# A change to a kernel

A Trainium2 kernel in Tile for eight cores. Each change is traced through the code before it is run; then its result is given, and at the end why.

## The inputs

From the reference program:

~~~python
kernel_name = 'mk_cond_resid_d1_seqx_r2_7f8ea8'
_drawn_inputs = setup_float32
def setup_float32(seed: int=0):
    np.random.seed(seed)
    _w = jnp.asarray
    def _rec_inputs():
        import jax
        import jax.numpy as jnp
        _rk = jax.random.key(0)
        x = -5.722e-05 + 0.9998 * jax.random.normal(jax.random.fold_in(_rk, 1), (2, 2048, 512), jnp.float32)
        _lenS = 2048 - jax.random.randint(jax.random.fold_in(_rk, 7), (2,), 0, max(1, 2048 // 4) + 1, jnp.int32)
        _lenS2 = 2048 - jax.random.randint(jax.random.fold_in(_rk, 8), (2,), 0, max(1, 2048 // 4) + 1, jnp.int32)
        cond_1024 = -0.0142567 + 1.00875 * jax.random.normal(jax.random.fold_in(_rk, 11), (2, 512), jnp.float32)
        return (x, cond_1024)
    x, cond_1024 = _rec_inputs()
    def _L0_cond_setup():
        import jax, jax.numpy as jnp
        import numpy as np
        MODEL_DIM = 512
        NUM_HEADS = 16
        HEAD_DIM = MODEL_DIM // NUM_HEADS
        BATCH = 16
        KEY_LEN = 2048
        key = jax.random.key(0)
        ks = jax.random.split(key, 10)
        u = lambda k, shape: jax.random.uniform(k, shape, jnp.float32, -0.5, 0.5)
        return {'hidden_states': jax.random.normal(ks[0], (BATCH, 1, MODEL_DIM), jnp.float32), 'key_value_states': jax.random.normal(ks[1], (BATCH, KEY_LEN, MODEL_DIM), jnp.float32), 'Wq': u(ks[2], (MODEL_DIM, MODEL_DIM)), 'bq': u(ks[3], (MODEL_DIM,)), 'Wk': u(ks[4], (MODEL_DIM, MODEL_DIM)), 'bk': u(ks[5], (MODEL_DIM,)), 'Wv': u(ks[6], (MODEL_DIM, MODEL_DIM)), 'bv': u(ks[7], (MODEL_DIM,)), 'Wo': u(ks[8], (MODEL_DIM, MODEL_DIM)), 'bo': u(ks[9], (MODEL_DIM,))}
    _L0_cond_all = _L0_cond_setup()
    _L0_cond_in = {k: v for k, v in _L0_cond_all.items() if k in ('Wq', 'bq', 'Wk', 'bk', 'Wv', 'bv', 'Wo', 'bo')}
    del _L0_cond_all
    return {'x': x, 'cond_1024': cond_1024, 'L0_cond_Wq': _L0_cond_in['Wq'], 'L0_cond_bq': _L0_cond_in['bq'], 'L0_cond_Wk': _L0_cond_in['Wk'], 'L0_cond_bk': _L0_cond_in['bk'], 'L0_cond_Wv': _L0_cond_in['Wv'], 'L0_cond_bv': _L0_cond_in['bv'], 'L0_cond_Wo': _L0_cond_in['Wo'], 'L0_cond_bo': _L0_cond_in['bo']}
def setup_float32(seed=0):
    import zlib
    import numpy as np
    out = dict(_drawn_inputs(seed))
    spreads = {}
    factors = {'L0_cond_bo': 5.945}
    for name, (base, spread) in spreads.items():
        noise = np.random.default_rng([zlib.crc32(name.encode()), seed]).standard_normal(out[name].shape)
        drawn = base * np.exp(spread * noise) if base else spread * noise
        out[name] = jnp.asarray(drawn.astype(out[name].dtype))
    for name, factor in factors.items():
        out[name] = (out[name] * factor).astype(out[name].dtype)
    return out
def setup_inputs():
    return {k: jnp.asarray(v).astype(jnp.bfloat16) for k, v in setup_float32(0).items()}
~~~

## The kernel

This version passes the check below.

~~~python
import concourse.bass as bass
from concourse import mybir
from concourse.libnrt import (
    PhysicalAddress,
    get_dma_mask_from_physical,
    logical_to_physical_core_id,
)
BF = mybir.dt.bfloat16
F32 = mybir.dt.float32
ALU = mybir.AluOpType
ACTF = mybir.ActivationFunctionType
ENG = mybir.EngineType
PIECES = [(0, 1), (1, 2), (2, 4)]
ORDER = [
    (0, 0), (1, 0), (4, 0), (0, 1), (2, 0), (1, 1), (5, 0), (3, 0), (4, 1), (6, 0), (5, 1),
    (7, 0), (2, 1), (0, 2), (1, 2), (3, 1), (4, 2), (6, 1), (5, 2), (7, 1),
    (2, 2), (3, 2), (6, 2), (7, 2),
]
def input_shard_spec():
    q = ("core_b", "hbm")
    return {
        "x": ("core_a", q, None),
        "cond_1024": ("core_a", None),
        "L0_cond_Wq": (q, None),
        "L0_cond_bq": (q,),
        "L0_cond_Wk": (q, None),
        "L0_cond_bk": (q,),
    }
def to_rank0(arm, r=None):
    base = arm.logical - arm.logical % 8
    src = arm.pa.phys if r is None else logical_to_physical_core_id(base + r, arm.node_id_4)
    phys = logical_to_physical_core_id(base, arm.node_id_4)
    mask = get_dma_mask_from_physical(src, phys)
    pa = PhysicalAddress.from_phys(phys, node_id=arm.node_id_4)
    return pa.pnc, arm.pa.rid, mask
def kernel(tc, ins, outs):
    nc = tc.nc
    out = outs[0]
    x, cond = ins["x"], ins["cond_1024"]
    Wq, bq = ins["L0_cond_Wq"], ins["L0_cond_bq"]
    Wk, bk = ins["L0_cond_Wk"], ins["L0_cond_bk"]
    Wv, bv = ins["L0_cond_Wv"], ins["L0_cond_bv"]
    Wo, bo = ins["L0_cond_Wo"], ins["L0_cond_bo"]
    P = 128
    scale = float(1.0 / (32.0 ** 0.5))
    groups = [list(range(8))]
    ov = out.rearrange("b (s p j) o -> p (b s) j o", p=P, j=4)
    with (
        tc.sbuf_pool(name="sb", bufs=1) as sb,
        tc.psum_pool(name="pt", bufs=2) as pt,
        tc.psum_pool(name="ps", bufs=1) as ps,
        tc.psum_pool(name="pv", bufs=1) as pv,
        tc.psum_pool(name="po", bufs=2) as po,
    ):
        pid = nc.vector.partition_id()
        def tl(shape, name, dt=BF):
            return sb.tile(shape, dt, name=name)
        cond_s, wq_s, wk_s = tl([P, 512], "cond_s"), tl([P, 512], "wq_s"), tl([P, 512], "wk_s")
        bq_s, bk_s = tl([P, 1], "bq_s"), tl([P, 1], "bk_s")
        bo_s, bv_s = tl([1, 512], "bo_s"), tl([P, 4], "bv_s")
        x_s = [tl([P, 1, 512], "x_s0"), tl([P, 1, 512], "x_s1"), tl([P, 2, 512], "x_s2")]
        xr = [x_s[0][:, 0], x_s[1][:, 0], x_s[2][:, 0], x_s[2][:, 1]]
        wv_s = [tl([P, 2, 512], f"wv_s{h}") for h in range(2)]
        wo_s = [tl([P, 2, 512], f"wo_s{h}") for h in range(2)]
        xv = x[0].rearrange("(p j) i -> p j i", j=4)
        wvv = Wv[:, :].rearrange("(p c) i -> p c i", c=4)
        wov = Wo[:, :].rearrange("(o p) c -> p o c", p=P)
        zz = tl([P, 512], "zz")
        ones = tl([1, P], "ones")
        at_s = tl([4, 528], "at_s")
        warm = tl([P, 1], "warm")
        ident, sel2, sel = tl([P, P], "ident"), tl([32, 2, P], "sel2"), tl([32, P], "sel")
        hmask = tl([P, 4], "hmask", F32)
        at_all = tl([32, 528], "at_all")
        big = tl([P, 8, 4, 512], "big")
        nc.gpsimd.memset(ident[:], 1.0)
        nc.gpsimd.affine_select(
            out=ident[:], in_=ident[:], compare_op=ALU.is_equal, fill=0.0,
            base=0, pattern=[[-1, P]], channel_multiplier=1,
        )
        nc.gpsimd.memset(hmask[:], scale)
        nc.gpsimd.affine_select(
            out=hmask[:], in_=hmask[:], compare_op=ALU.is_ge, fill=0.0,
            base=0, pattern=[[-32, 4]], channel_multiplier=1,
        )
        nc.gpsimd.affine_select(
            out=hmask[:], in_=hmask[:], compare_op=ALU.is_ge, fill=0.0,
            base=31, pattern=[[32, 4]], channel_multiplier=-1,
        )
        nc.gpsimd.dma_start(out=bv_s[:], in_=bv[:].rearrange("(p c) -> p c", c=4))
        nc.gpsimd.dma_start(out=bo_s[:], in_=bo[:].unsqueeze(0))
        nc.gpsimd.memset(sel2[:], 1.0)
        nc.gpsimd.affine_select(
            out=sel2[:], in_=sel2[:], compare_op=ALU.is_ge, fill=0.0,
            base=0, pattern=[[128, 2], [1, 128]], channel_multiplier=-8,
        )
        nc.gpsimd.affine_select(
            out=sel2[:], in_=sel2[:], compare_op=ALU.is_ge, fill=0.0,
            base=7, pattern=[[-128, 2], [-1, 128]], channel_multiplier=8,
        )
        with (
            tc.collective(
                replica_groups=groups, shared_outs=[at_all[:], big[:]], sems=25
            ) as cc,
            tc.manual_schedule(engines={ENG.PE, ENG.Activation, ENG.DVE}),
        ):
            s_at = cc.sems[24]
            nc.vector.memset(zz[:], 0.0)
            nc.vector.memset(ones[:], 1.0)
            nc.vector.memset(warm[:], 0.0)
            nc.vector.memset(at_s[:, 512:528], 0.0)
            nc.scalar.dma_start(out=cond_s[:], in_=cond[:, :].broadcast_to([P, 512]))
            nc.sync.dma_start(out=wq_s[:], in_=Wq[:, :])
            nc.sync.dma_start(out=bq_s[:], in_=bq[:].unsqueeze(1))
            nc.sync.dma_start(out=wk_s[:], in_=Wk[:, :])
            nc.sync.dma_start(out=x_s[0][:], in_=xv[:, 0:1])
            nc.sync.dma_start(out=wv_s[0][:], in_=wvv[:, 0:2])
            nc.sync.dma_start(out=bk_s[:], in_=bk[:].unsqueeze(1))
            nc.sync.dma_start(out=wv_s[1][:], in_=wvv[:, 2:4])
            nc.sync.dma_start(out=wo_s[0][:], in_=wov[:, 0:2])
            nc.scalar.activation(warm[:], warm[:], ACTF.Copy)
            d = ps.tile([P, 512], F32, name="d", tag="d")
            def dummy(n, w=512):
                for _ in range(n):
                    nc.tensor.matmul(d[:, 0:w], zz[:, 0:P], zz[:, 0:w], start=True, stop=True)
            def copy(eng, dst, src):
                if eng == "a":
                    nc.scalar.copy(dst, src)
                else:
                    nc.vector.tensor_copy(dst, src)
            def transposes(dst_sb, blocks, eng):
                t = pt.tile([P, 4, P], BF, name="t", tag="t")
                for k, b in enumerate(blocks):
                    nc.tensor.transpose(t[:, k], b, ident[:])
                copy(eng, dst_sb, t[:])
            wvT = [tl([P, 4, P], f"wvT{c}") for c in range(4)]
            woT = [tl([P, 4, 256], f"woT{h}") for h in range(2)]
            xT = [tl([P, 4, P], f"xT{j}") for j in range(4)]
            V = [tl([P, 4, P], f"V{j}") for j in range(4)]
            attn = [tl([P, P], f"attn{j}") for j in range(4)]
            ctx = [tl([P, 4, P], f"ctx{j}") for j in range(4)]
            ot = [tl([P, b - a, 512], f"ot{k}") for k, (a, b) in enumerate(PIECES)]
            otr = [ot[0][:, 0], ot[1][:, 0], ot[2][:, 0], ot[2][:, 1]]
            def do_xT(j, eng):
                transposes(xT[j][:], [xr[j][:, i * P:(i + 1) * P] for i in range(4)], eng)
            def do_wvT(c, eng):
                transposes(wvT[c][:], [wv_s[c // 2][:, c % 2, i * P:(i + 1) * P] for i in range(4)], eng)
            def do_woT(o, eng):
                b = wo_s[o // 2][:, o % 2].rearrange("p (c f) -> p f c", f=4)
                transposes(woT[o // 2][:, :, (o % 2) * P:(o % 2 + 1) * P], [b[:, c] for c in range(4)], eng)
            def do_V(j, eng):
                v = pv.tile([P, 4, P], F32, name="v", tag="v")
                for c in range(4):
                    for i in range(4):
                        nc.tensor.matmul(v[:, c], wvT[c][:, i], xT[j][:, i], start=(i == 0), stop=(i == 3))
                for c in range(4):
                    nc.scalar.activation(V[j][:, c], v[:, c], ACTF.Identity, bias=bv_s[:, c:c + 1])
            def do_sc(j):
                sc = ps.tile([P, P], F32, name="sc", tag="ps2")
                nc.tensor.matmul(sc[:], sbr[:], ones[:], start=True, stop=False)
                for i in range(4):
                    nc.tensor.matmul(sc[:], arep[:, i], xT[j][:, i], start=False, stop=(i == 3))
                nc.vector.tensor_scalar(attn[j][:], sc[:], 0.0, 1.0, op0=ALU.max, op1=ALU.min)
            def do_ctx(j):
                nc.vector.tensor_mul(
                    ctx[j][:], V[j][:], attn[j][:].unsqueeze(1).broadcast_to([P, 4, P])
                )
            ops = {}
            def do_out(j, h):
                if h == 0:
                    ops[j] = po.tile([P, 512], F32, name="o_p", tag="o")
                o = ops[j][:, h * 256:(h + 1) * 256]
                nc.tensor.matmul(o, ones[:], bo_s[:, h * 256:(h + 1) * 256], start=True, stop=False)
                for c in range(4):
                    nc.tensor.matmul(o, ctx[j][:, c], woT[h][:, c], start=False, stop=(c == 3))
            def do_add(j, a=0, b=512):
                nc.vector.tensor_add(otr[j][:, a:b], ops[j][:, a:b], xr[j][:, a:b])
            dummy(8)
            do_xT(0, "a")
            bqf = tl([P, 1], "bqf", F32)
            qtmp = tl([P, 512], "qtmp", F32)
            q, hb = tl([P, 1], "q", F32), tl([P, 4], "hb", F32)
            qblk = tl([P, 4], "qblk")
            nc.vector.tensor_copy(bqf[:], bq_s[:])
            nc.vector.tensor_scalar(hb[:], hmask[:], bqf[:], None, op0=ALU.mult)
            nc.vector.scalar_tensor_tensor(
                out=qtmp[:], in0=wq_s[:], scalar=1.0, in1=cond_s[:], op0=ALU.mult, op1=ALU.mult,
                accum_out=q[:],
            )
            nc.vector.scalar_tensor_tensor(
                out=qblk[:], in0=hmask[:], scalar=q[:], in1=hb[:], op0=ALU.mult, op1=ALU.add,
            )
            dummy(1)
            at_p = ps.tile([4, 512], F32, name="at_p", tag="ps")
            sb_p = ps.tile([4, 1], F32, name="sb_p", tag="ps2")
            nc.tensor.matmul(at_p[:], qblk[:], wk_s[:], start=True, stop=True)
            nc.tensor.matmul(sb_p[:], qblk[:], bk_s[:], start=True, stop=True)
            nc.scalar.copy(at_s[:, 0:192], at_p[:, 0:192])
            nc.vector.tensor_copy(at_s[:, 192:512], at_p[:, 192:512])
            nc.vector.tensor_copy(at_s[:, 512:513], sb_p[:])
            for t in (wo_s[1], x_s[1], x_s[2]):
                nc.vector.tensor_copy(t[0:1, 0, 0:1], at_s[0:1, 192:193])
            nc.sync.dma_start(out=wo_s[1][:], in_=wov[:, 2:4])
            nc.sync.dma_start(out=x_s[1][:], in_=xv[:, 1:2])
            nc.sync.dma_start(out=x_s[2][:], in_=xv[:, 2:4])
            nc.vector.tensor_copy(
                sel[:], sel2[:].rearrange("q b p -> q (b p)")[:, bass.ds((pid // 4) * 128, 128)]
            )
            inc = cc.remote_dma_broadcast_einops(
                at_all[:], at_s[:], remote_sem=s_at, repeat="R p f -> S (R p) f"
            )
            cc.wait_inc(s_at, inc, acquire=[at_all[:]])
            dummy(3)
            do_wvT(0, "v")
            do_wvT(1, "a")
            dummy(2)
            do_wvT(2, "v")
            do_wvT(3, "a")
            arep_p = ps.tile([P, 4, P], F32, name="arep_p", tag="ps")
            sbr_p = ps.tile([1, P], F32, name="sbr_p", tag="ps2")
            arep, sbr = tl([P, 4, P], "arep"), tl([1, P], "sbr")
            nc.tensor.matmul(sbr_p[:], at_all[:, 512:513], sel[:], start=True, stop=True)
            for i in range(4):
                nc.tensor.matmul(arep_p[:, i], at_all[:, i * P:(i + 1) * P], sel[:], start=True, stop=True)
            nc.vector.tensor_copy(sbr[:], sbr_p[:])
            nc.scalar.copy(arep[:, 0:2], arep_p[:, 0:2])
            nc.vector.tensor_copy(arep[:, 2:4], arep_p[:, 2:4])
            do_V(0, "a")
            do_sc(0)
            do_woT(0, "v")
            do_ctx(0)
            do_woT(1, "a")
            do_out(0, 0)
            do_add(0, 0, 256)
            do_woT(2, "a")
            do_woT(3, "v")
            do_out(0, 1)
            do_add(0, 256, 512)
            do_xT(1, "a")
            do_V(1, "a")
            do_sc(1)
            do_ctx(1)
            do_xT(2, "a")
            do_out(1, 0)
            do_out(1, 1)
            do_add(1)
            do_V(2, "a")
            do_sc(2)
            do_ctx(2)
            do_xT(3, "a")
            do_V(3, "a")
            do_out(2, 0)
            do_out(2, 1)
            do_add(2)
            do_sc(3)
            do_ctx(3)
            do_out(3, 0)
            do_out(3, 1)
            do_add(3)
            for arm in tc.SwitchCoreId([ENG.Pool, ENG.SP], n=512):
                r = arm.logical % 8
                if r == 0:
                    for s, k in ORDER:
                        a, b = PIECES[k]
                        if s == 0:
                            nc.sync.dma_start(out=ov[:, 0, a:b], in_=ot[k][:])
                        else:
                            n = bin(to_rank0(arm, s)[2]).count("1")
                            cc.wait_inc(cc.sems[s * 3 + k], n, acquire=[big[:, s, a:b]])
                            nc.sync.dma_start(out=ov[:, s, a:b], in_=big[:, s, a:b])
                else:
                    pnc, rid, mask = to_rank0(arm)
                    for k, (a, b) in enumerate(PIECES):
                        cc.remote_dma(
                            big[:, r, a:b], ot[k][:], remote_sem=cc.sems[r * 3 + k],
                            pid=pnc, routing_id=rid, dma_engine_mask=mask,
                        )
~~~

## The check

Each version is built for the chip and then run in the instruction-level simulator with its race detector on. The run must end, and the outputs must be finite and agree with the reference within bounds. A version can fail by a data race, a semaphore race, a deadlock, NaN or inf, wrong values, a read of memory that it has not written, or a refusal by the build. The simulator fills memory that was never written with NaN and refuses most reads of bytes that still belong to an earlier tile. Tile gives a tile its slot at its first write; tiles of one tag take their slots in the order in which the code first writes them, while other ready work may be reordered; a deadlock over slots is found when the kernel is built.

## Change 1, to the kernel above

~~~diff
--- before.py
+++ after.py
@@ -52,10 +52,9 @@
         tc.psum_pool(name="pv", bufs=1) as pv,
         tc.psum_pool(name="po", bufs=2) as po,
     ):
-        pid = nc.vector.partition_id()
         def tl(shape, name, dt=BF):
             return sb.tile(shape, dt, name=name)
-        cond_s, wq_s, wk_s = tl([P, 512], "cond_s"), tl([P, 512], "wq_s"), tl([P, 512], "wk_s")
+        cond_s, wq_s, wk_s = tl([1, 512], "cond_s"), tl([P, 512], "wq_s"), tl([P, 512], "wk_s")
         bq_s, bk_s = tl([P, 1], "bq_s"), tl([P, 1], "bk_s")
         bo_s, bv_s = tl([1, 512], "bo_s"), tl([P, 4], "bv_s")
         x_s = [tl([P, 1, 512], "x_s0"), tl([P, 1, 512], "x_s1"), tl([P, 2, 512], "x_s2")]
@@ -67,58 +66,43 @@
         wov = Wo[:, :].rearrange("(o p) c -> p o c", p=P)
         zz = tl([P, 512], "zz")
         ones = tl([1, P], "ones")
-        at_s = tl([4, 528], "at_s")
         warm = tl([P, 1], "warm")
-        ident, sel2, sel = tl([P, P], "ident"), tl([32, 2, P], "sel2"), tl([32, P], "sel")
-        hmask = tl([P, 4], "hmask", F32)
-        at_all = tl([32, 528], "at_all")
+        ident = tl([P, P], "ident")
+        hmask, hb, bqf = tl([P, 4], "hmask", F32), tl([P, 4], "hb", F32), tl([P, 1], "bqf", F32)
+        a_s = tl([P, 5, 4], "a_s")
+        a_all = tl([P, 8, 5, 4], "a_all")
         big = tl([P, 8, 4, 512], "big")
         nc.gpsimd.memset(ident[:], 1.0)
         nc.gpsimd.affine_select(
             out=ident[:], in_=ident[:], compare_op=ALU.is_equal, fill=0.0,
             base=0, pattern=[[-1, P]], channel_multiplier=1,
         )
-        nc.gpsimd.memset(hmask[:], scale)
-        nc.gpsimd.affine_select(
-            out=hmask[:], in_=hmask[:], compare_op=ALU.is_ge, fill=0.0,
-            base=0, pattern=[[-32, 4]], channel_multiplier=1,
-        )
-        nc.gpsimd.affine_select(
-            out=hmask[:], in_=hmask[:], compare_op=ALU.is_ge, fill=0.0,
-            base=31, pattern=[[32, 4]], channel_multiplier=-1,
-        )
         nc.gpsimd.dma_start(out=bv_s[:], in_=bv[:].rearrange("(p c) -> p c", c=4))
         nc.gpsimd.dma_start(out=bo_s[:], in_=bo[:].unsqueeze(0))
-        nc.gpsimd.memset(sel2[:], 1.0)
-        nc.gpsimd.affine_select(
-            out=sel2[:], in_=sel2[:], compare_op=ALU.is_ge, fill=0.0,
-            base=0, pattern=[[128, 2], [1, 128]], channel_multiplier=-8,
-        )
-        nc.gpsimd.affine_select(
-            out=sel2[:], in_=sel2[:], compare_op=ALU.is_ge, fill=0.0,
-            base=7, pattern=[[-128, 2], [-1, 128]], channel_multiplier=8,
-        )
         with (
             tc.collective(
-                replica_groups=groups, shared_outs=[at_all[:], big[:]], sems=25
+                replica_groups=groups, shared_outs=[a_all[:], big[:]], sems=25
             ) as cc,
             tc.manual_schedule(engines={ENG.PE, ENG.Activation, ENG.DVE}),
         ):
             s_at = cc.sems[24]
+            nc.vector.memset(ones[:], 1.0)
             nc.vector.memset(zz[:], 0.0)
-            nc.vector.memset(ones[:], 1.0)
             nc.vector.memset(warm[:], 0.0)
-            nc.vector.memset(at_s[:, 512:528], 0.0)
-            nc.scalar.dma_start(out=cond_s[:], in_=cond[:, :].broadcast_to([P, 512]))
+            nc.vector.memset(a_s[:], 0.0)
+            nc.vector.memset(hmask[:], 0.0)
+            for h in range(4):
+                nc.vector.memset(hmask[32 * h:32 * h + 32, h:h + 1], scale)
             nc.sync.dma_start(out=wq_s[:], in_=Wq[:, :])
+            nc.sync.dma_start(out=cond_s[:], in_=cond[:, :])
+            nc.sync.dma_start(out=wv_s[0][:], in_=wvv[:, 0:2])
             nc.sync.dma_start(out=bq_s[:], in_=bq[:].unsqueeze(1))
             nc.sync.dma_start(out=wk_s[:], in_=Wk[:, :])
             nc.sync.dma_start(out=x_s[0][:], in_=xv[:, 0:1])
-            nc.sync.dma_start(out=wv_s[0][:], in_=wvv[:, 0:2])
+            nc.sync.dma_start(out=wv_s[1][:], in_=wvv[:, 2:4])
             nc.sync.dma_start(out=bk_s[:], in_=bk[:].unsqueeze(1))
-            nc.sync.dma_start(out=wv_s[1][:], in_=wvv[:, 2:4])
             nc.sync.dma_start(out=wo_s[0][:], in_=wov[:, 0:2])
-            nc.scalar.activation(warm[:], warm[:], ACTF.Copy)
+            nc.scalar.activation(warm[:], warm[:], ACTF.Identity)
             d = ps.tile([P, 512], F32, name="d", tag="d")
             def dummy(n, w=512):
                 for _ in range(n):
@@ -148,110 +132,119 @@
             def do_woT(o, eng):
                 b = wo_s[o // 2][:, o % 2].rearrange("p (c f) -> p f c", f=4)
                 transposes(woT[o // 2][:, :, (o % 2) * P:(o % 2 + 1) * P], [b[:, c] for c in range(4)], eng)
-            def do_V(j, eng):
-                v = pv.tile([P, 4, P], F32, name="v", tag="v")
-                for c in range(4):
+            vps = {}
+            def do_V(j, cs):
+                if cs[0] == 0:
+                    vps[j] = pv.tile([P, 4, P], F32, name="v", tag="v")
+                for c in cs:
                     for i in range(4):
-                        nc.tensor.matmul(v[:, c], wvT[c][:, i], xT[j][:, i], start=(i == 0), stop=(i == 3))
-                for c in range(4):
-                    nc.scalar.activation(V[j][:, c], v[:, c], ACTF.Identity, bias=bv_s[:, c:c + 1])
+                        nc.tensor.matmul(vps[j][:, c], wvT[c][:, i], xT[j][:, i], start=(i == 0), stop=(i == 3))
+            def ev_V(j, cs):
+                for c in cs:
+                    nc.scalar.activation(V[j][:, c], vps[j][:, c], ACTF.Identity, bias=bv_s[:, c:c + 1])
+            rb = (nc.tensor.partition_id() // 4) * 4
             def do_sc(j):
                 sc = ps.tile([P, P], F32, name="sc", tag="ps2")
-                nc.tensor.matmul(sc[:], sbr[:], ones[:], start=True, stop=False)
+                def lhs(i, np_):
+                    return a_all[0:np_, bass.ds(rb, 4), i].unsqueeze(3).broadcast_to([np_, 4, 4, 8])
                 for i in range(4):
-                    nc.tensor.matmul(sc[:], arep[:, i], xT[j][:, i], start=False, stop=(i == 3))
+                    nc.tensor.matmul(sc[:], lhs(i, P), xT[j][:, i], start=(i == 0), stop=False)
+                nc.tensor.matmul(sc[:], lhs(4, 1), ones[:], start=False, stop=True)
                 nc.vector.tensor_scalar(attn[j][:], sc[:], 0.0, 1.0, op0=ALU.max, op1=ALU.min)
-            def do_ctx(j):
+            def do_ctx(j, a=0, b=4):
                 nc.vector.tensor_mul(
-                    ctx[j][:], V[j][:], attn[j][:].unsqueeze(1).broadcast_to([P, 4, P])
+                    ctx[j][:, a:b], V[j][:, a:b], attn[j][:].unsqueeze(1).broadcast_to([P, b - a, P])
+                )
+            def do_ctx_direct(j, c):
+                nc.vector.scalar_tensor_tensor(
+                    out=ctx[j][:, c], in0=vps[j][:, c], scalar=bv_s[:, c:c + 1], in1=attn[j][:],
+                    op0=ALU.add, op1=ALU.mult,
                 )
             ops = {}
-            def do_out(j, h):
-                if h == 0:
+            def do_out(j, h, cs=(0, 1, 2, 3)):
+                if h == 0 and cs[0] == 0:
                     ops[j] = po.tile([P, 512], F32, name="o_p", tag="o")
                 o = ops[j][:, h * 256:(h + 1) * 256]
-                nc.tensor.matmul(o, ones[:], bo_s[:, h * 256:(h + 1) * 256], start=True, stop=False)
-                for c in range(4):
+                if cs[0] == 0:
+                    nc.tensor.matmul(o, ones[:], bo_s[:, h * 256:(h + 1) * 256], start=True, stop=False)
+                for c in cs:
                     nc.tensor.matmul(o, ctx[j][:, c], woT[h][:, c], start=False, stop=(c == 3))
             def do_add(j, a=0, b=512):
                 nc.vector.tensor_add(otr[j][:, a:b], ops[j][:, a:b], xr[j][:, a:b])
-            dummy(8)
-            do_xT(0, "a")
-            bqf = tl([P, 1], "bqf", F32)
-            qtmp = tl([P, 512], "qtmp", F32)
-            q, hb = tl([P, 1], "q", F32), tl([P, 4], "hb", F32)
-            qblk = tl([P, 4], "qblk")
+            dummy(5)
+            cb = ps.tile([P, 512], F32, name="cb", tag="ps")
+            nc.tensor.matmul(cb[:], ones[:], cond_s[:], start=True, stop=True)
+            dummy(2)
+            qtmp, q, qblk = tl([P, 512], "qtmp", F32), tl([P, 1], "q", F32), tl([P, 4], "qblk")
+            nc.vector.scalar_tensor_tensor(
+                out=qtmp[:], in0=wq_s[:], scalar=1.0, in1=cb[:], op0=ALU.mult, op1=ALU.mult,
+                accum_out=q[:],
+            )
             nc.vector.tensor_copy(bqf[:], bq_s[:])
             nc.vector.tensor_scalar(hb[:], hmask[:], bqf[:], None, op0=ALU.mult)
             nc.vector.scalar_tensor_tensor(
-                out=qtmp[:], in0=wq_s[:], scalar=1.0, in1=cond_s[:], op0=ALU.mult, op1=ALU.mult,
-                accum_out=q[:],
-            )
-            nc.vector.scalar_tensor_tensor(
                 out=qblk[:], in0=hmask[:], scalar=q[:], in1=hb[:], op0=ALU.mult, op1=ALU.add,
             )
-            dummy(1)
-            at_p = ps.tile([4, 512], F32, name="at_p", tag="ps")
-            sb_p = ps.tile([4, 1], F32, name="sb_p", tag="ps2")
-            nc.tensor.matmul(at_p[:], qblk[:], wk_s[:], start=True, stop=True)
-            nc.tensor.matmul(sb_p[:], qblk[:], bk_s[:], start=True, stop=True)
-            nc.scalar.copy(at_s[:, 0:192], at_p[:, 0:192])
-            nc.vector.tensor_copy(at_s[:, 192:512], at_p[:, 192:512])
-            nc.vector.tensor_copy(at_s[:, 512:513], sb_p[:])
+            do_wvT(0, "a")
+            do_wvT(1, "a")
+            a_p = ps.tile([P, 5, 4], F32, name="a_p", tag="ps")
+            for i in range(4):
+                nc.tensor.matmul(a_p[:, i], wk_s[:, i * P:(i + 1) * P], qblk[:], start=True, stop=True)
+            do_xT(0, "a")
+            sb_p = ps.tile([1, 4], F32, name="sb_p", tag="ps2")
+            nc.tensor.matmul(sb_p[:], bk_s[:], qblk[:], start=True, stop=True)
+            nc.vector.tensor_copy(a_s[:, 0:4], a_p[:, 0:4])
+            nc.vector.tensor_copy(a_s[0:1, 4], sb_p[:])
             for t in (wo_s[1], x_s[1], x_s[2]):
-                nc.vector.tensor_copy(t[0:1, 0, 0:1], at_s[0:1, 192:193])
+                nc.vector.tensor_copy(t[0:1, 0, 0:1], a_s[0:1, 4, 0:1])
             nc.sync.dma_start(out=wo_s[1][:], in_=wov[:, 2:4])
             nc.sync.dma_start(out=x_s[1][:], in_=xv[:, 1:2])
             nc.sync.dma_start(out=x_s[2][:], in_=xv[:, 2:4])
-            nc.vector.tensor_copy(
-                sel[:], sel2[:].rearrange("q b p -> q (b p)")[:, bass.ds((pid // 4) * 128, 128)]
+            inc = cc.remote_dma_broadcast_einops(
+                a_all[:].rearrange("p r i h -> p r (i h)"), a_s[:].rearrange("p i h -> p (i h)"),
+                remote_sem=s_at, repeat="R p f -> S p R f",
             )
-            inc = cc.remote_dma_broadcast_einops(
-                at_all[:], at_s[:], remote_sem=s_at, repeat="R p f -> S (R p) f"
-            )
-            cc.wait_inc(s_at, inc, acquire=[at_all[:]])
-            dummy(3)
-            do_wvT(0, "v")
-            do_wvT(1, "a")
-            dummy(2)
+            cc.wait_inc(s_at, inc, acquire=[a_all[:]])
+            dummy(1)
             do_wvT(2, "v")
             do_wvT(3, "a")
-            arep_p = ps.tile([P, 4, P], F32, name="arep_p", tag="ps")
-            sbr_p = ps.tile([1, P], F32, name="sbr_p", tag="ps2")
-            arep, sbr = tl([P, 4, P], "arep"), tl([1, P], "sbr")
-            nc.tensor.matmul(sbr_p[:], at_all[:, 512:513], sel[:], start=True, stop=True)
-            for i in range(4):
-                nc.tensor.matmul(arep_p[:, i], at_all[:, i * P:(i + 1) * P], sel[:], start=True, stop=True)
-            nc.vector.tensor_copy(sbr[:], sbr_p[:])
-            nc.scalar.copy(arep[:, 0:2], arep_p[:, 0:2])
-            nc.vector.tensor_copy(arep[:, 2:4], arep_p[:, 2:4])
-            do_V(0, "a")
+            do_V(0, (0, 1))
+            ev_V(0, (0, 1))
             do_sc(0)
             do_woT(0, "v")
-            do_ctx(0)
+            do_ctx(0, 0, 2)
             do_woT(1, "a")
-            do_out(0, 0)
+            do_V(0, (2, 3))
+            do_ctx_direct(0, 2)
+            do_ctx_direct(0, 3)
+            do_out(0, 0, (0, 1))
+            do_woT(2, "a")
+            do_out(0, 0, (2, 3))
             do_add(0, 0, 256)
-            do_woT(2, "a")
-            do_woT(3, "v")
+            do_woT(3, "a")
+            do_xT(1, "v")
             do_out(0, 1)
             do_add(0, 256, 512)
-            do_xT(1, "a")
-            do_V(1, "a")
+            do_V(1, (0, 1, 2, 3))
+            ev_V(1, (0, 1, 2, 3))
             do_sc(1)
             do_ctx(1)
             do_xT(2, "a")
+            do_xT(3, "a")
+            do_V(2, (0, 1))
             do_out(1, 0)
             do_out(1, 1)
             do_add(1)
-            do_V(2, "a")
+            do_V(2, (2, 3))
+            ev_V(2, (0, 1, 2, 3))
             do_sc(2)
             do_ctx(2)
-            do_xT(3, "a")
-            do_V(3, "a")
+            do_V(3, (0, 1))
             do_out(2, 0)
             do_out(2, 1)
             do_add(2)
+            do_V(3, (2, 3))
+            ev_V(3, (0, 1, 2, 3))
             do_sc(3)
             do_ctx(3)
             do_out(3, 0)
~~~

### Trace

1. Hunks in order.
- Hunk 1: `pid` on the vector engine is dropped. `cond_s` shrinks to [1, 512].
- Hunk 2: `at_s`, `sel2`, `sel`, `at_all` go; `a_s` [128, 5, 4] and `a_all` [128, 8, 5, 4] come. `hmask` moves from Pool selects to DVE memsets. The collective shares `a_all` and `big`, still `sems=25`. The DMAs are reordered and the warm activation becomes Identity.
- Hunk 3: `do_V` splits into `do_V`/`ev_V`, `do_sc` reads `a_all` through a PE register, and `do_ctx_direct` reads PSUM. `cb`, `a_p` use tag "ps"; `sb_p`, `sc` use "ps2". The broadcast pattern is `"R p f -> S p R f"`, and the tail order changes.

2. Does the new `hmask` equal the old? The old selects kept `scale` where 32h <= p <= 32h+31. The new zero memset covers [128, 4]; then h=0 writes partitions 0..31 of column 0, h=1 32..63 of column 1, and h=3 96..127 of column 3. Starts are at quadrant boundaries, and the tracked WAW orders zero before block. Equal.

3. Is `cond_s` on one partition enough? `nc.tensor.matmul(cb[:], ones[:], cond_s[:]...)` has K=1, M=128, N=512: every partition gets the row, exact in fp32, in one 2 KiB bank. `ones` is memset first and `cond_s` loaded by sync. The DVE op takes `wq_s` from SBUF and `cb` from PSUM, so one PSUM tensor input. That is within the Trainium skill's PSUM limit of one per VectorE instruction.

4. Order of `hb` and `q`: `bqf` is copied, `hb` made, `q` accumulated, then `qblk` reads all three. Each write precedes its read in DVE program order, with Tile's semaphores between.

5. Shapes of the projected query. `a_p[:, i]` = `wk_s[:, iP:(i+1)P]`.T @ `qblk` is [128, 4]: partition p holds feature 128i+p, column h the head. The four `start=True` matmuls share one bank, each clearing bits of finished groups; no later matmul adds to those columns, so nothing is lost. `sb_p` = `bk_s`.T @ `qblk` is [1, 4], matching `a_s[0:1, 4]`. Column 4 of `a_p` is unwritten, but the copy reads only `0:4`.

6. Is any byte of `a_s` unwritten when broadcast? `nc.vector.memset(a_s[:], 0.0)` fills all [128, 5, 4] first; row 4 on partitions 1..127 stays zero. The gate copies into `wo_s[1]`, `x_s[1]`, `x_s[2]` read `a_s[0:1, 4, 0:1]`, shape [1, 1] on both sides.

7. Broadcast. The source is [128, 20], the destination [128, 8, 20], and the pattern puts sender R at free position R. Core 0 fills elements 0..19, core 3 60..79, core 7 140..159 of every partition, disjoint and covering all 160. The expected count comes from the returned `inc`, used in `cc.wait_inc(s_at, inc, acquire=[a_all[:]])`. `s_at` is index 24; the output semaphores are s*3+k, at most 23, so no sharing. Rows are 40 bytes; the skill's DMA page says SDMA does read-modify-write below 512 B, in a row about line rate. It does not say that neighbouring bytes are lost, so this stays a residual doubt. The builder's einops code is not shown.

8. Do the columns of `lhs` match the old selector? Old: column p of block b picks q=(128b+p)//8, with q=4R+h. New: `bass.ds(rb, 4)` picks R=rb..rb+3, then h, then 8 repeats, so column p=(R-rb)*32+h*8+rep. For p=0: R=rb, h=0; for p=77: R=rb+2, h=1, and old q-32b/2 is 77//8=9=2*4+1; for p=127: R=rb+3, h=3. With b=pid//4, rb=4b, so pid 0..3 gives 0..3 and 4..7 gives 4..7. The range ends at 8, in bounds.

9. Is that stationary operand legal? It has a partition dim plus free pairs (20, 4), (1, 4), (0, 8): start address plus three free dims fit the 4-D layout in the skill's SBUF page, and count 4*4*8=128 columns. The partition step is one row. The offset is a PE register, as `nc.tensor.partition_id()` belongs to the engine that reads it. For `lhs(4, 1)`, K=1 against `ones` [1, 128]. Nothing printed refuses this; whether the builder accepts a register offset with a zero-step dim here is not shown.

10. Accumulation in `sc`: i=0 has start, i=1..3 add, and the bias matmul has stop. No other group uses that bank while open, since "ps2" has one slot.

11. Split groups. `do_V(0, (0, 1))` completes c=0,1, each with start at i=0 and stop at i=3. `do_V(0, (2, 3))` clears bits later, but not data, and c=0,1 were finished. Could ACT still be reading c=0,1 while PE writes c=2? Tile's same-bank tracking within a tensor serializes those engines, so the bank collision closes. `do_out(0, 0, (0, 1))` leaves a group open over `do_woT(2, "a")`, which writes a `pt` bank; the (2, 3) part then adds to intact bits. h=1 opens after h=0 stops.

12. `do_ctx_direct(0, 2)`: (v + bv) * attn, from v in PSUM (fp32), `attn` in SBUF and pointer `bv_s[:, 2:3]` in bf16. `bqf` was made fp32, which raises the question whether a bf16 pointer is refused. The Trainium skill on VectorE says a [P, 1] operand is read at its own dtype, bf16 included, and converted on load. The values equal the ACT path with one rounding less. c=2,3 of `ctx[0]` are written before `do_out(0, 0, (2, 3))`, and c=0,1 by `do_ctx(0, 0, 2)`.

13. Slots in program order. "ps": `cb` is read before `qblk`, which `a_p` needs. "ps2": `sb_p` is copied before `sc` 0. "v": tile 0's last reader is `do_ctx_direct(0, 3)`, before `do_V(1...)`; tile 1 is drained by `ev_V(1)` before `do_V(2, (0, 1))`; tile 2 by `ev_V(2)` before `do_V(3, (0, 1))`. "o": `ops[0]` is added before `ops[2]` opens; `ops[1]` before `ops[3]`. No old tile is read after its successor's first write. Banks: 2+3+1+2=8, unchanged.

14. Moved transposes: `do_xT(1, "v")` now precedes `do_out(0, 1)`. It needs `x_s[1]`, whose DMA follows the gate copy written much earlier, so there is no cycle. `do_xT(3)` precedes `do_V(3)`. `woT[1]` has both halves before `do_out(0, 1)`.

15. Forecast: no fault follows from the printed lines. The riskiest new access is the register-offset, zero-step read of `a_all` by PE; `cc.wait_inc(s_at, inc, acquire=[a_all[:]])` orders it and the index arithmetic of step 8 keeps it correct. What remains is builder refusal of an operand form or of the new broadcast pattern. A pass is expected.

Verdict before the run: it passes the check (chance of passing: 77 in 100).

### Result

The version was refused by the build.

~~~text
AssertionError: matmul: the stationary operand (lhsT) lowers to [[160, 128], [20, 4], [1, 4], [0, 8]], which must be a [K, M] pattern with exactly one free dimension (got 4 dims including the partition dim); slice or rearrange lhsT so its free dims merge (the compiler back end: "RHS AP can only have one free dimension")
~~~

## Trying a fix

The message refuses a matmul whose stationary operand lowers to four dims, where one free dim is allowed. It is `lhs(i, P)` in `do_sc`: `a_all` has 8*5*4 = 160 elements per partition, so 128 partitions step 160; `bass.ds(rb, 4)` steps 20 elements 4 times, the heads step 1, and the repeat steps 0 over 8. Steps 20, 1 and 0 cannot merge. The change set this off by dropping the packed `arep` and `sbr`. `lhs(4, 1)` has the same free dims. A repair must supply 128 adjacent columns per feature block. Vector copies of the received rows into one `arep` tile do so, once for all four `do_sc` calls, without the old selector matmuls. The offset must then come from the vector engine's partition id.

~~~diff
--- before.py
+++ after.py
@@ -53,4 +53,5 @@
         tc.psum_pool(name="po", bufs=2) as po,
     ):
+        pid = nc.vector.partition_id()
         def tl(shape, name, dt=BF):
             return sb.tile(shape, dt, name=name)
@@ -143,12 +144,11 @@
                 for c in cs:
                     nc.scalar.activation(V[j][:, c], vps[j][:, c], ACTF.Identity, bias=bv_s[:, c:c + 1])
-            rb = (nc.tensor.partition_id() // 4) * 4
+            rb = (pid // 4) * 4
+            arep = tl([P, 5, P], "arep")
             def do_sc(j):
                 sc = ps.tile([P, P], F32, name="sc", tag="ps2")
-                def lhs(i, np_):
-                    return a_all[0:np_, bass.ds(rb, 4), i].unsqueeze(3).broadcast_to([np_, 4, 4, 8])
                 for i in range(4):
-                    nc.tensor.matmul(sc[:], lhs(i, P), xT[j][:, i], start=(i == 0), stop=False)
-                nc.tensor.matmul(sc[:], lhs(4, 1), ones[:], start=False, stop=True)
+                    nc.tensor.matmul(sc[:], arep[:, i], xT[j][:, i], start=(i == 0), stop=False)
+                nc.tensor.matmul(sc[:], arep[0:1, 4], ones[:], start=False, stop=True)
                 nc.vector.tensor_scalar(attn[j][:], sc[:], 0.0, 1.0, op0=ALU.max, op1=ALU.min)
             def do_ctx(j, a=0, b=4):
@@ -209,4 +209,10 @@
             do_wvT(2, "v")
             do_wvT(3, "a")
+            for i in range(5):
+                n = P if i < 4 else 1
+                nc.vector.tensor_copy(
+                    arep[0:n, i].rearrange("p (r h e) -> p r h e", r=4, h=4),
+                    a_all[0:n, bass.ds(rb, 4), i].unsqueeze(3).broadcast_to([n, 4, 4, 8]),
+                )
             do_V(0, (0, 1))
             ev_V(0, (0, 1))
~~~

Each stationary slice is now 128 adjacent columns, and the bias slice has one partition. The copies keep column p = 32*r + 8*h + e, so the products keep their meaning. They follow every write that feeds this core's send, so they close no cycle. `arep` adds 5*128*2 = 1280 bytes per partition and no PSUM. The new risk is the register-offset, zero-step source on the vector engine; a hidden one is the bf16 pointer in `do_ctx_direct`, not reached before. Chance of passing: 80 in 100.

The patched version passed the check.

The run confirms that the dense `arep` is accepted and that the register-offset, zero-step source works on the vector engine. The bf16 pointer in `do_ctx_direct` was accepted too; all this holds for the check, as nothing was run on a chip. The patch cures the fault for the check. The sentence before it that a repair must supply adjacent columns is too strict: the message asks for one free dim and does not ask for step 1, and the dense tile is one way to give it. The patch gives up the direct read of `a_all` by the tensor engine, and puts five vector copies before `do_sc(0)`; the broadcast layout stays.

## Why change 1 failed

The rule comes from the message: outside the `DoubleRow` perf modes, a stationary operand must lower to exactly one free dimension, and having 128 columns in all is not enough. Adjacent dims like these, each with a count above 1, merge only where the outer step equals the inner step times the inner count. Before the change, selector matmuls and copies built a dense `arep` and `sbr`, so `arep[:, i]` had one free dim.

On a chip. The build refuses this version, so no program exists and nothing reaches a chip.

The trace in hindsight. Step 9 went wrong: "start address plus three free dims fit the 4-D layout in the skill's SBUF page". It listed the pairs (20, 4), (1, 4), (0, 8) correctly, then took a general operand encoding for the builder's rule on the stationary operand. Whether the dims merge was never tested, though 20 is not 1*4 and 1 is not 0*8. The dense `arep[:, i]` of the kernel before the change was a hint, not a proof. The Trainium skill's SBUF page describes operands with more dims; the message is narrower and decides here.

Step 15 named this very access and refusal of an operand form, but left it as a residual and forecast a pass. The patched version shows that the same view is accepted as the source of a vector copy.

Step 4 also misreads the code: it gives the old order. In the changed code `q` is accumulated before `bqf` is copied and `hb` made, and `qblk` reads `hmask`, `q` and `hb`, not `bqf`. Its conclusion that each write precedes its read stands. The runs showed no second fault.

To carry over. When a change feeds a sliced or broadcast view straight to a matmul as lhsT, outside the `DoubleRow` perf modes, write out its step and count pairs and check that the free dims merge into one; a zero-step repeat inside a unit-step dim does not merge, and copying the view into a tile whose free dims do merge is one repair.
